# A change to a kernel

A Trainium2 kernel in raw Bass. Each change is traced through the code before it is run; then its result is given, and at the end why.

## The inputs

From the reference program:

~~~python
kernel_name = 'mk_conv_preact_d4_conv_nchw512_r2_b0df36'
~~~

The reference program's inputs, by name, type and shape:

~~~text
x: float32 [2, 256, 32, 32]
L0_conv_dw_w: float32 [256, 1, 3, 3]
L0_conv_dw_b: float32 [256]
L0_conv_ln_g: float32 [256]
L0_conv_ln_b: float32 [256]
L0_conv_off_w: float32 [256, 288]
L0_conv_off_b: float32 [288]
L0_conv_mask_w: float32 [256, 144]
L0_conv_mask_b: float32 [144]
L0_conv_in_w: float32 [256, 256]
L0_conv_in_b: float32 [256]
L0_conv_out_w: float32 [256, 256]
L0_conv_out_b: float32 [256]
L1_conv_w_pw1: float32 [512, 256]
L1_conv_w_pw2: float32 [256, 512]
L1_conv_star_scale: float32 [1]
L1_conv_star_bias: float32 [1]
L1_conv_rw_fc1_w: float32 [128, 256, 1, 1]
L1_conv_rw_fc1_b: float32 [128]
L1_conv_rw_conv_w: float32 [128, 128, 1, 1]
L1_conv_rw_conv_b: float32 [128]
L1_conv_rw_fc2_w: float32 [2048, 128, 1, 1]
L1_conv_rw_fc2_b: float32 [2048]
L1_conv_sp_fc1_w: float32 [128, 256, 3, 3]
L1_conv_sp_fc1_b: float32 [128]
L1_conv_sp_fc2_w: float32 [2048, 128, 3, 3]
L1_conv_sp_fc2_b: float32 [2048]
L1_conv_complex_weights: float32 [32, 17, 4, 2]
L1_conv_spatial_weights: float32 [32, 32, 4]
L2_conv_w_qkv: float32 [768, 256]
L2_conv_w_dw: float32 [768, 1, 5, 5]
L2_conv_w_pw: float32 [768, 8, 1, 1]
L2_conv_w_proj: float32 [256, 512]
L2_conv_bn_gamma: float32 [256]
L2_conv_bn_beta: float32 [256]
L2_conv_bn_mean: float32 [256]
L2_conv_bn_var: float32 [256]
L3_conv_dw_w: float32 [256, 1, 3, 3]
L3_conv_dw_b: float32 [256]
L3_conv_bn1_g: float32 [256]
L3_conv_bn1_b: float32 [256]
L3_conv_bn1_m: float32 [256]
L3_conv_bn1_v: float32 [256]
L3_conv_pw_w: float32 [256, 256, 1, 1]
L3_conv_pw_b: float32 [256]
L3_conv_bn2_g: float32 [256]
L3_conv_bn2_b: float32 [256]
L3_conv_bn2_m: float32 [256]
L3_conv_bn2_v: float32 [256]
~~~

## The kernel

This version passes the check below. Parts that the changes do not touch are left out, as marked.

~~~python
from contextlib import ExitStack
import numpy as np
import concourse.bass as bass
from concourse import mybir
F32 = mybir.dt.float32
I32 = mybir.dt.int32
BF16 = mybir.dt.bfloat16
ALU = mybir.AluOpType
ACT = mybir.ActivationFunctionType
AX = mybir.AxisListType
B, C, H, W = 2, 256, 32, 32
PIX = H * W
P = 128
HALVES = C // P
COLS = B * PIX
PAD = 2
HP = H + 2 * PAD
BANK = 512
CHUNKS = COLS // BANK
G, K2 = 16, 9
XX = W // 2
NOM = 3 * G * K2
GH = G // HALVES
CG = C // G
XG = XX * GH
NPT = K2 * XG
ND = 5
MED, NF = 2 * C, 4
KM = MED // P
WT = 8
TILES = B * WT
FILTER_PART = [0, 0, 0, 1, 1, 2]
ROUTE_PART = [0, 1, 2, 0, 1, 0]
# ... lines 34 to 49 stand in the diff
DW_THRESH, PW_THRESH = 4.0, 0.001
GN_EPS = 1e-5
PE_TAPS = {(1, 0): 3, (1, 1): 4}
DW_ACC = {(0, 0): 4, (1, 0): 0, (1, 1): 2}
DW_ORDER = [(0, 0), (1, 0), (1, 1)]
# ... lines 55 to 57 left out
REACH = H
PADDED = H + 2 * REACH
class Steps:
    def __init__(self, engine, sem):
        self.engine, self.sem, self.n = engine, sem, 0
    def add(self, ins):
        ins.then_inc(self.sem, 1)
        self.n += 1
        return self.n
    def link(self, ins):
        self.add(ins)
        self.engine.wait_ge(self.sem, self.n)
    def upto(self, n):
        self.engine.wait_ge(self.sem, n)
def channel_columns():
    names, at = {}, 0
# ... lines 74 to 80 left out
def mixer_kernel(nc, x_in, out, w, xpad_dram, general_dram):
    cv_at, cv_n = channel_columns()
    with ExitStack() as ctx:
        def sem(name):
            return ctx.enter_context(nc.semaphore(name))
        arena_words = 53000
        arena = ctx.enter_context(nc.sbuf_tensor("arena", [P, arena_words], F32))
        psum = ctx.enter_context(nc.psum_tensor("psum", [P, 8, BANK], F32))
        def words(at, n):
            assert at + n <= arena_words, (at, n)
            return arena[:, at:at + n]
# ... lines 92 to 95 left out
        X = take(HALVES * COLS).rearrange("p (h b q) -> p h b q", h=HALVES, b=B)
        Z = take(HALVES * B * HP * HP).rearrange("p (i y x) -> p i y x", y=HP, x=HP)
        z_base = HALVES * COLS
        ident = take(P)
        gmean = take(P)
        head_mask = take(P)
# ... lines 102 to 127 left out
        s_x_new = sem("x_updated")
# ... lines 129 to 222 left out
        s_uo = [sem(f"bounce_out_{b}") for b in range(B)]
        s_vi = [sem(f"bounce_in_{j}") for j in range(TILES)]
# ... lines 225 to 234 left out
        ya = [words(z_base + 512 * j, 512) for j in range(2)]
        yb = [words(z_base + 1024 + 512 * j, 512) for j in range(2)]
        y_w = [words(z_base + 2048 + 512 * j, 512) for j in range(2)]
        spec = [at.rearrange("p (a c) -> p a c", a=2) for at in
                (words(z_base + 3072, 1024), words(z_base + 4096, 1024), sr_act[:, 0:1024], sr_act[:, 1024:2048],
                 spare_spec)]
        NS = len(spec)
        o = L
        Zc2 = words(z_base, HALVES * COLS).rearrange("p (i q) -> p i q", q=PIX)
# ... lines 244 to 272 stand in the diff
        s_w2, s_w2b, s_bnv, s_bnsd, s_bn = sem("l2_weights_loaded"), sem("l2_late_weights"), sem("bn_var"), sem("bn_sd"), sem("bn_ready")
        s_qb, s_qkv, s_qp, s_qf = sem("qkv_border_zero"), sem("qkv"), sem("qkv_padded"), sem("qkv_flat")
# ... lines 275 to 304 stand in the diff
        s_tp = sem("tap_product")
        s_ta = sem("tap_product_added")
        def tap_view(t, a, b):
            dy, dx = divmod(a, 5)
            return padq[:, t, b, dy:dy + H, dx:dx + W]
        def filter_tap(eng, t, b, a):
            wt = col("dw2_w", t * K5 + a)
            if a == TENSOR_TAPS[t]:
# ... lines 313 to 319 stand in the diff
        tap3 = words(o, 9 * P).rearrange("p (a m) -> p a m", a=9); o += 9 * P
        h3 = words(o, HALVES * COLS).rearrange("p (i q) -> p i q", q=PIX); o += HALVES * COLS
        o3 = words(o, HALVES * COLS).rearrange("p (i q) -> p i q", q=PIX); o += HALVES * COLS
        pk = small[:, 424:440].rearrange("p (a i) -> p a i", a=4)
        tap3_tmp = [words(o + 1024 * j, 1024) for j in range(2)]; o += 2048
# ... lines 325 to 331 left out
        def filter3(eng, i, tap):
            dst = h3[:, i, :].rearrange("p (y x) -> p y x", y=H)
# ... lines 334 to 528 left out
        def _(pe):
# ... lines 530 to 716 left out
            for i in range(TILES + 1):
                if 2 <= i < TILES:
                    spatial_weight(i)
                if i >= 1:
# ... lines 721 to 724 left out
                    if n < 2:
                        pe.wait_ge(s_yb, TILES)
# ... lines 727 to 735 left out
                    if n % 4 == 3:
                        pe.wait_ge(s_o1e, n + 1)
                        pe.wait_ge(s_i2e, TILES)
                        for mh in range(HALVES):
                            j = n // 4 * 2 + mh
                            if j >= 4:
                                pe.wait_ge(s_x_new, 8 + j - 3)
# ... lines 743 to 750 left out
            for i in range(QKV_TILES * CHUNKS):
                t, c = Q_ORDER[i // CHUNKS], i % CHUNKS
                if i >= 4:
                    pe.wait_ge(s_qp, i - 3)
                    pe.wait_ge(s_qf, i - 3)
                for k in range(HALVES):
# ... lines 757 to 894 stand in the diff
            pe.wait_ge(s_taps, 2)
            for c in range(2):
                for tap in range(9):
                    dy, dx = divmod(tap, 3)
# ... lines 899 to 903 left out
            for b in range(B):
# ... lines 905 to 912 left out
        def _(dve):
            v = nc.vector
            me = Steps(dve, s_dve)
            def moments(chunks):
                for i, c in chunks:
                    n = me.add(v.bn_stats(st[:, i, c, :], X.rearrange("p h b q -> p (h b) q")[:, i, c * BANK:(c + 1) * BANK]))
                return n
# ... lines 920 to 1095 left out
            v.tensor_tensor(logits1, logits1, lg_max.unsqueeze(1).to_broadcast([P, NF, 16]), ALU.subtract).then_inc(s_rl, 1)
# ... lines 1097 to 1104 left out
            for g_, j in enumerate(ROUTE_PART):
                ins = v.tensor_copy(rparts[:, :, g_, :], rpart[j].rearrange("p f n -> p n f"))
                if g_ < PARTS - 1:
                    me.add(ins)
            ins.then_inc(s_rd, 1)
# ... lines 1110 to 1118 left out
            def update_x1(m):
                b, q = divmod(m, 2)
                for mh in range(HALVES):
                    j = 2 * m + mh
                    dve.wait_ge(s_p2, j + 1)
                    xv = X[:, mh, b].rearrange("p (j o) -> p o j", o=WT)[:, 4 * q:4 * q + 4, :]
                    v.tensor_tensor(xv, psum[:, 4 + j % 4, :].rearrange("p (o j) -> p o j", o=4), xv, ALU.add).then_inc(s_x_new, 1)
            for i in range(TILES):
                dve.wait_ge(s_sw, i + 1)
                v.tensor_tensor(xp[:, i, :], xp[:, i, :], psum[:, i % 2, :], ALU.mult).then_inc(s_xw, 1)
                if i % 4 == 1 and i >= 5:
                    update_x1(i // 4 - 1)
                if i == TILES - 2:
                    dve.wait_ge(s_x_new, 12)
                    moments([(0, 0), (0, 1), (2, 0), (2, 1)])
# ... lines 1134 to 1201 stand in the diff
            dve.wait_ge(s_zb, 3)
            def keep_flags(a_, i, data, thresh):
                me.link(v.tensor_reduce(pk[:, 2 * a_, i:i + 1], data, AX.X, ALU.max))
                me.link(v.tensor_scalar(pk[:, 2 * a_ + 1, i:i + 1], pk[:, 2 * a_, i:i + 1], thresh, None, ALU.is_ge))
                return pk[:, 2 * a_ + 1, i:i + 1]
# ... lines 1207 to 1210 left out
            for i in (0, 1):
                for tap in range(9):
# ... lines 1213 to 1216 left out
                    ins = filter3(v, i, tap)
                    if tap < 8:
                        tap_n = me.add(ins)
                    else:
                        ins.then_inc(s_dw3, 1)
# ... lines 1222 to 1229 left out
            for a_, i in enumerate((0, 2, 1, 3)):
                dve.wait_ge(s_o3, a_ + 1)
                keep = keep_flags(1, i, o3[:, i, :], PW_THRESH)
                xv = X.rearrange("p h b q -> p (h b) q")[:, i, :]
                v.scalar_tensor_tensor(xv, o3[:, i, :], keep, xv, ALU.mult, ALU.add).then_inc(s_x_new, 1)
        @block.scalar
        def _(act):
# ... lines 1237 to 1385 left out
            a.activation(route[:, 0:2, :], psum[0:PARTS * NF, 4:6, :], ACT.Copy).then_inc(s_rtc, 1)
            for i in range(TILES + 2):
                if i + NS < TILES:
                    copy_spectrum(i + NS)
                if i >= 2:
# ... lines 1391 to 1393 left out
                    if n == 0:
                        act.wait_ge(s_uo[0], 16 * WT)
                        act.wait_ge(s_uo[1], 16 * WT)
                    a.activation(U[b][:, t, :], psum[:, 6 + n % 2, :], ACT.Copy).then_inc(s_i2e, 1)
            for n in range(TILES):
                b, t = divmod(n, WT)
                act.wait_ge(s_o1, n + 1)
                if t == 0:
                    act.wait_ge(s_uo[b], 32 * WT)
                a.activation(OT[b][:, :, t, :], psum[:, 2 + n % 2, :].rearrange("p (k j) -> p k j", k=KM), ACT.Copy).then_inc(s_o1e, 1)
            group_norm(2, Zc2)
            made = [0]
            def tap_products(count):
                for n in range(made[0], min(count, len(pool_taps))):
                    t, tap, b = pool_taps[n]
                    act.wait_ge(s_qp, CHUNKS * (Q_ORDER.index(t) + 1))
                    if n >= 3:
                        act.wait_ge(s_ta, n - 2)
                    a.activation(tap_tmp(n).rearrange("p (y x) -> p y x", y=H), tap_view(t, tap, b), ACT.Copy,
                                 scale=col("dw2_w", t * K5 + tap)).then_inc(s_tp, 1)
                    made[0] = n + 1
            act.wait_ge(s_qb, 1)
            for i in range(QKV_TILES * CHUNKS):
                t, c = Q_ORDER[i // CHUNKS], i % CHUNKS
                b, yh = divmod(c, 2)
                act.wait_ge(s_qkv, i + 1)
                a.activation(padq[:, t, b, 2 + 16 * yh:18 + 16 * yh, 2:2 + W], psum[:, i % 4, :].rearrange("p (y x) -> p y x", y=16),
                             ACT.Copy).then_inc(s_qp, 1)
                dst = flat[t][:, c * BANK:(c + 1) * BANK]
                if t in (1, 3):
                    a.activation(dst, psum[:, i % 4, :], ACT.Copy).then_inc(s_qf, 1)
                elif t in (0, 2):
# ... lines 1426 to 1456 stand in the diff
                        ins = a.activation(dst, bank, ACT.Relu, accum_out=kacc[rows, 1, t // 2, q:q + 1])
# ... lines 1458 to 1482 stand in the diff
            ins.then_inc(s_taps, 1)
            group_norm(3, None)
            act.wait_ge(s_z, 12)
            act.wait_ge(s_zb, 3)
            def rectify(i):
                h = i // 2
                scale, bias = bn_inv[:, 2 + h:3 + h], bn_off[:, 2 + h:3 + h]
                if i == 2:
                    act.wait_ge(s_dwt, 3)
                    a.activation(h3[:, i, :].rearrange("p (c q) -> p c q", c=2), psum[:, 0:2, :], ACT.Relu, scale=scale, bias=bias).then_inc(s_h3, 1)
                else:
                    act.wait_ge(s_dw3, (1, 2, 0, 3)[i])
                    a.activation(h3[:, i, :], h3[:, i, :], ACT.Relu, scale=scale, bias=bias).then_inc(s_h3, 1)
            for tap in range(POOL_TAPS3):
                if tap >= 2:
                    act.wait_ge(s_dwa, L0_PRODUCTS + tap - 1)
                a.activation(tap3_tmp[tap % 2].rearrange("p (y x) -> p y x", y=H), tap3_view(3, tap),
                             ACT.Copy, scale=col("dw3_w", 9 + tap)).then_inc(s_dwp, 1)
# ... lines 1501 to 1504 left out
            for n, i in enumerate((0, 2, 1, 3)):
# ... lines 1506 to 1508 left out
                a.activation(o3[:, i, :].rearrange("p (c q) -> p c q", c=2), psum[:, bank:bank + 2, :], ACT.Relu,
                             scale=bn_inv[:, 4 + h:5 + h], bias=bn_off[:, 4 + h:5 + h]).then_inc(s_o3, 1)
        @block.gpsimd
        def _(pool):
# ... lines 1513 to 1523 left out
            for tap in range(9):
                pool.wait_ge(s_dwp, tap + 1)
                dst = x1cm[:, 0, PIX:2 * PIX]
# ... lines 1527 to 1544 left out
            for ky in range(3):
                for kx in range(3):
# ... lines 1547 to 1549 left out
                    ins = g.tensor_tensor(window, window, wk1.rearrange("p (i j g) -> p i j g", i=3, j=3), ALU.add)
# ... lines 1551 to 1581 left out
            pool.wait_ge(s_x_new, 16)
            borders = padq.rearrange("p t b y x -> p (t b) y x")
            g.memset(borders[:, :, 0:2, :], 0.0)
            g.memset(borders[:, :, 2 + H:, :], 0.0)
            g.memset(borders[:, :, 2:2 + H, 0:2], 0.0)
            g.memset(borders[:, :, 2:2 + H, 2 + W:], 0.0).then_inc(s_qb, 1)
            me.link(g.memset(denw, 0.0))
            pool.wait_ge(s_w2b, 64)
            for half in range(2):
                rows = y_rows(half)
                me.link(g.tensor_tensor(pwm[rows], pwm[rows], head_mask[rows, HALF * half:HALF * half + HALF].unsqueeze(1).to_broadcast([HALF, QKV_TILES, HALF]), ALU.mult))
            def tap_matrices(t):
# ... lines 1594 to 1628 stand in the diff
                pool.wait_ge(s_dwp, L0_PRODUCTS + tap + 1)
                if tap == 0:
                    g.tensor_copy(h3[:, 3, :], tap3_tmp[0]).then_inc(s_dwa, 1)
                else:
                    pool.wait_ge(s_dwa, L0_PRODUCTS + tap)
                    g.tensor_tensor(h3[:, 3, :], h3[:, 3, :], tap3_tmp[tap % 2], ALU.add).then_inc(s_dwa, 1)
def host_arrays(**i):
    at, n = channel_columns()
    cv = np.zeros((P, n), np.float32)
    def put(name, a):
        a = np.asarray(a, np.float32).reshape(-1, P, *np.shape(a)[1:]).reshape(-1, P, int(np.prod(np.shape(a)[1:]) or 1))
        lo, hi = at[name]
        cv[:, lo:hi] = a.transpose(1, 0, 2).reshape(P, hi - lo)
    put("dw0_w", i["L0_conv_dw_w"].reshape(C, 9))
    for name, src in (("dw0_b", "dw_b"), ("ln_g", "ln_g"), ("ln_b", "ln_b"), ("out_b", "out_b")):
# ... lines 1644 to 1650 left out
    part = np.repeat(FILTER_PART, NF)
# ... lines 1652 to 1667 left out
    bias = np.stack([i["L1_conv_rw_fc2_b"]] * 2 + [i["L1_conv_sp_fc2_b"]] * 2)
# ... lines 1669 to 1688 left out
    for gr in range(2):
# ... lines 1690 to 1698 left out
    rows = []
# ... lines 1700 to 1712 left out
        for j, (ky, part) in enumerate(comps[t]):
# ... lines 1714 to 1718 left out
    rows = dft_rows()
# ... lines 1720 to 1736 left out
    for n, (ky, kx, part) in enumerate(dft_rows()):
# ... lines 1738 to 1744 left out
def kernel(**inputs):
# ... lines 1746 to 1755 left out
    aps["bounce"] = nc.dram_tensor("bounce", (2, B, P, WT, MED), F32).ap()
# ... lines 1757 to 1759 left out
~~~

## The check

Each version is built for the chip and then run in the instruction-level simulator with its race detector on. The run must end, and the outputs must be finite and agree with the reference within bounds. A version can fail by a data race, a semaphore race, a deadlock, NaN or inf, wrong values, a read of memory that it has not written, or a refusal by the build. The simulator fills memory that was never written with NaN and refuses most reads of bytes that still belong to an earlier tile.

## Change 1, to the kernel above

~~~diff
--- before.py
+++ after.py
@@ -34,16 +34,18 @@
 PARTS = len(FILTER_PART)
 QKV_TILES = 6
 K5 = 25
-TENSOR_TAPS = [10, 10, 10, 10, 6, 6]
+TENSOR_TAPS = [8, 4, 8, 4, 8, 8]
 HALF = P // 2
 QUARTERS = [(0, 0, 0), (1, 0, 1), (0, 1, 1), (1, 1, 0)]
-Y_UNITS = [(0, 0), (0, 1), (2, 0), (2, 1), (4, 0), (4, 1), (1, 0), (1, 1), (3, 0), (5, 0), (5, 1), (3, 1)]
-SETS_WITH_KV, SETS_PER_NUMERATOR = 10, 4
-WEIGH_AT, WEIGH_LOCAL_AT = 16, 60
-MASK_AT, INVERT_AT = 50, 52
-DIVIDE_AT, DIVIDE_EVERY = 57, 4
-UNITS_DUE = [1, 4, 6]
-PRODUCTS_BEFORE = [30, 30, 30, 50, 54, 58, 64, 70, 75, 76, 76, 76]
+Y_UNITS = [(t, b) for b in range(B) for t in (0, 2, 4, 1, 3, 5)]
+REST_WITHIN = [0, 5, 5, 1, 1, 5, 5, 5, 5, 1, 1, 0]
+SETS_WITH_KV, SETS_PER_PAIR = 8, 6
+WEIGH_AT, WEIGH_LOCAL_AT = 18, 46
+MASK_AT = [60, 97]
+INVERT_AT = [63, 99]
+WEIGH_QUERIES_AT = [67, 73, 79, 85, 102, 106]
+UPDATE_AT = [110, 113, 117, 120]
+PRODUCTS_BEFORE = [31, 34, 39, 42, 45, 54, 63, 71, 76, 84, 84, 84]
 EARLY_PRODUCTS = 14
 QROW = H + 4
 ATT_EPS = 1e-15
@@ -244,29 +246,27 @@
         spare_tmp = words(z_base + HALVES * COLS, 1024)
         rden = words(z_base + HALVES * COLS, BANK)
         qkvw = words(o, 2 * 768).rearrange("p (k c) -> p k c", k=2)
-        num_s = [words(at, BANK) for at in (o, o + BANK)]; o += 1536
-        num_s1 = num_s + [words(z_base + BANK * j, BANK) for j in range(6)]
+        o += 1536
         pwm = words(o, QKV_TILES * HALF).rearrange("p (t m) -> p t m", t=QKV_TILES); o += QKV_TILES * HALF
-        EARLY_MATRICES, LATE_MATRIX = [0, 2, 4, 1, 5], 3
-        pwt_at = {LATE_MATRIX: z_base + 3 * PIX}
-        for t in EARLY_MATRICES:
-            pwt_at[t] = o
+        MATRIX_ORDER = [0, 1, 2, 3, 4, 5]
+        pwt = []
+        for t in range(QKV_TILES):
+            pwt.append(words(o, TENSOR_TAPS[t] * HALF).rearrange("p (a m) -> p a m", m=HALF))
             o += TENSOR_TAPS[t] * HALF
-        pwt = [words(pwt_at[t], TENSOR_TAPS[t] * HALF).rearrange("p (a m) -> p a m", m=HALF) for t in range(QKV_TILES)]
         projw = words(o, 1024).rearrange("p (k c) -> p k c", k=4); o += 1024
         head_cols = words(o, 32); o += 32
         head_rows = words(o, 2 * P).rearrange("p (g m) -> p g m", g=2); o += 2 * P
         vkm = words(o, 1024).rearrange("p (s b g m) -> p s b g m", s=2, b=B, g=2); o += 1024
         denw = words(o, 256).rearrange("p (s b g m) -> p s b g m", s=2, b=B, g=2); o += 256
         turned = [words(o + 512 * j, 512) for j in range(2)]
-        proj_s = turned; o += 1024
+        o += 1024
         padq_at = o
         padq = words(o, QKV_TILES * B * QROW * QROW).rearrange("p (t b y x) -> p t b y x", t=QKV_TILES, b=B, y=QROW); o += QKV_TILES * B * QROW * QROW
         flat = [words(o + COLS * t, COLS) for t in range(QKV_TILES)]; o += QKV_TILES * COLS
-        tile_pad = B * QROW * QROW
-        local = [words(o, COLS), flat[0], words(o + COLS, COLS), flat[1], words(o + 2 * COLS, COLS),
-                 words(padq_at, COLS)]; o += 3 * COLS
-        att = [flat[2], flat[3], words(padq_at + 2 * tile_pad, COLS), words(padq_at + 3 * tile_pad, COLS)]
+        local_at = o; o += 3 * COLS
+        local = [[words(local_at + PIX * t, PIX) for t in range(QKV_TILES)],
+                 [flat[0][:, 0:PIX], flat[1][:, 0:PIX], flat[0][:, PIX:], flat[1][:, PIX:], flat[3][:, 0:PIX], flat[3][:, PIX:]]]
+        merged = flat[2].rearrange("p (s b g m) -> p s b g m", s=2, b=B, g=2)
         kacc = small[:, 370:386].rearrange("p (s g c) -> p s g c", s=2, g=2)
         ksum = small[:, 386:394].rearrange("p (s g b) -> p s g b", s=2, g=2)
         bnv, bnsd, bn_inv, bnt, bn_off = (small[:, 394 + 6 * j:400 + 6 * j] for j in range(5))
@@ -275,30 +275,38 @@
         s_dnw = sem("denominator_weights")
         s_pwm = sem("tap_matrices_ready")
         s_tr, s_trc, s_vk, s_vkm = sem("kv_turned"), sem("kv_turned_copied"), sem("vk"), sem("vk_masked")
-        s_den, s_rc, s_num, s_rb, s_ns, s_att = (sem("denominators"), sem("denominators_inverted"), sem("numerators"),
-                                                 sem("inverse_spread"), sem("numerators_copied"), sem("attended"))
+        s_den, s_rc, s_mg, s_mgc, s_rb, s_att = (sem("denominators"), sem("denominators_inverted"), sem("projection_merged"),
+                                                 sem("projection_merged_copied"), sem("inverse_spread"), sem("queries_weighted"))
         s_dwd, s_yq, s_yqe = sem("filtered_by_dve"), sem("local_qkv"), sem("local_qkv_copied")
-        s_pj, s_pje = sem("proj"), sem("proj_scaled")
-        Q_ORDER = [0, 4, 1, 2, 3, 5]
+        s_pj, s_xoff = sem("proj"), sem("bn_offsets_added")
+        Q_ORDER = [0, 1, 3, 2, 4, 5]
         ACC_BANK = 6
         filter_acc = psum[:, ACC_BANK:ACC_BANK + 2, :].rearrange("p t (y x) -> p (t y) x", x=W)
-        DEN_BANK = 1
+        def den_bank(part):
+            return 0 if part else 1
+        def turned_bank(n):
+            return 4 + n % 2 if n < TILES else 0
         def vk_sum(src, b):
-            return psum[:, 6 + b, 0:2 * P] if src else psum[:, 0, 2 * P * b:2 * P * (b + 1)]
+            return psum[:, 1, 0:2 * P] if src else psum[:, 0, 2 * P * b:2 * P * (b + 1)]
         sets_before = [sum(TENSOR_TAPS[t] for t, b in Y_UNITS[:n]) for n in range(len(Y_UNITS) + 1)]
         def y_banks(n):
             return (2, 3) if n % 2 == 0 else (4, 5)
         def y_rows(half):
             return slice(HALF * half, HALF * half + HALF)
-        def num_bank(n):
-            return 1 if n < 8 else 2 + n % 2
+        def merged_bank(m):
+            return (0, 1, 1, 1)[m]
         def spread_bank(n):
-            return 0 if n < 8 else 4 + n % 2
-        ATTEND_ORDER = [(b, c, gr) for b in range(B) for c in range(2) for gr in range(2)]
-        POOL_TILES = [4, 5]
-        DVE_TILES = [0, 2, 1, 3]
-        pool_taps = [(t, a, b) for t in POOL_TILES for a in range(TENSOR_TAPS[t], K5) for b in range(B)]
-        early_tmp = [local[2][:, 0:PIX], local[2][:, PIX:COLS], spare_tmp]
+            return (6, 7, 0, 1)[n - 12] if n >= 12 else n % 2
+        def proj_bank(i):
+            return (0, 1, 0, 1, 2, 3, 4, 5)[i]
+        ATTEND = [(src, b, c, gr) for src in range(2) for b in range(B) for gr in range(2) for c in range(2)]
+        def queries(src, b, gr):
+            return local[b][4 + gr] if src else flat[4 + gr][:, b * PIX:(b + 1) * PIX]
+        POOL_TILES = [1, 3]
+        DVE_TILES = [0, 2, 4, 5]
+        DVE_UNITS = [(t, b) for b in range(B) for t in DVE_TILES]
+        pool_taps = [(t, a, b) for b in range(B) for a in range(TENSOR_TAPS[POOL_TILES[0]], K5) for t in POOL_TILES]
+        early_tmp = [local[0][4], local[0][5], spare_tmp]
         late_tmp = [Zc2[:, j, :] for j in range(3)]
         def tap_tmp(n):
             return (early_tmp if n < EARLY_PRODUCTS else late_tmp)[n % 3]
@@ -313,7 +321,7 @@
                 return eng.tensor_scalar(filter_acc, tap_view(t, a, b), wt, None, ALU.mult)
             dst = filter_acc
             if a == K5 - 1:
-                dst = local[t][:, b * PIX:(b + 1) * PIX].rearrange("p (y x) -> p y x", y=H)
+                dst = local[b][t].rearrange("p (y x) -> p y x", y=H)
             return eng.scalar_tensor_tensor(dst, tap_view(t, a, b), wt, filter_acc, ALU.mult, ALU.add)
         o = L
         pw3w = words(o, 512).rearrange("p (k c) -> p k c", k=2); o += 512
@@ -757,138 +765,167 @@
                     m = pe.matmul(psum[:, i % 4, :], qkvw[:, k, t * P:(t + 1) * P], z2[:, k, c * BANK:(c + 1) * BANK],
                                   start=(k == 0), stop=(k == 1))
                 m.then_inc(s_qkv, 1)
-            def key_value_products(src):
-                for i in range(TILES + 1):
-                    if i < TILES:
-                        b, t = divmod(i, WT)
-                        n = src * TILES + i
-                        if n >= 2:
-                            pe.wait_ge(s_trc, n - 1)
-                        for u in range(4):
-                            m = pe.transpose(psum[:, 4 + n % 2, u * P:(u + 1) * P], (local if src else flat)[u][:, i * P:(i + 1) * P], ident)
-                        m.then_inc(s_tr, 1)
-                        if src == 0 and i < SETS_WITH_KV:
-                            local_set(i)
-                    if i >= 1:
-                        b, t = divmod(i - 1, WT)
-                        n = src * TILES + i - 1
-                        pe.wait_ge(s_trc, n + 1)
-                        for gr in range(2):
-                            tk, tv = 2 * gr, 2 * gr + 1
-                            opens = t == 0 and gr == 0 and (src == 1 or b == 0)
-                            m = pe.matmul(vk_sum(src, b)[:, gr * P:(gr + 1) * P], turned[n % 2][:, tk * P:(tk + 1) * P],
-                                          turned[n % 2][:, tv * P:(tv + 1) * P], start=opens, stop=(t == WT - 1),
-                                          skip_group_check=True)
-                        m.then_inc(s_vk, 1)
-            def denominators(src, queries):
-                pe.wait_ge(s_dnw, src + 1)
+            def key_value_step(n):
+                src, b, t = n // TILES, n % TILES // WT, n % WT
+                if n >= TILES:
+                    pe.wait_ge(s_trc, n)
+                elif n >= 2:
+                    pe.wait_ge(s_trc, n - 1)
+                for u in range(4):
+                    part = local[b][u][:, t * P:(t + 1) * P] if src else flat[u][:, n * P:(n + 1) * P]
+                    m = pe.transpose(psum[:, turned_bank(n), u * P:(u + 1) * P], part, ident)
+                m.then_inc(s_tr, 1)
+            def key_value_product(n):
+                src, b, t = n // TILES, n % TILES // WT, n % WT
+                pe.wait_ge(s_trc, n + 1)
                 for gr in range(2):
-                    for b in range(B):
+                    tk, tv = 2 * gr, 2 * gr + 1
+                    opens = t == 0 and gr == 0 and (src == 1 or b == 0)
+                    m = pe.matmul(vk_sum(src, b)[:, gr * P:(gr + 1) * P], turned[n % 2][:, tv * P:(tv + 1) * P],
+                                  turned[n % 2][:, tk * P:(tk + 1) * P], start=opens, stop=(t == WT - 1),
+                                  skip_group_check=True)
+                m.then_inc(s_vk, 1)
+            def denominators(part):
+                src, batches = (0, range(B)) if part == 0 else (1, [part - 1])
+                pe.wait_ge(s_dnw, part + 1)
+                for gr in range(2):
+                    for b in batches:
                         for c in range(2):
                             j = 2 * b + c
-                            m = pe.matmul(psum[32 * j:32 * j + 32, DEN_BANK, :], denw[:, src, b, gr, :],
-                                          queries[gr][:, b * PIX + c * BANK:b * PIX + (c + 1) * BANK], start=(gr == 0), stop=(gr == 1))
+                            m = pe.matmul(psum[32 * j:32 * j + 32, den_bank(part), :], denw[:, src, b, gr, :],
+                                          queries(src, b, gr)[:, c * BANK:(c + 1) * BANK], start=(gr == 0), stop=(gr == 1))
                 m.then_inc(s_den, 1)
-            def numerator(src, queries, s_):
-                b, c, gr = ATTEND_ORDER[s_]
-                n = 8 * src + s_
-                if src == 0 and s_ == 0:
+            def merge_projection(m):
+                src, b = divmod(m, 2)
+                pe.wait_ge(s_vkm, m + 1)
+                for gr in range(2):
+                    ins = pe.matmul(psum[:, merged_bank(m), gr * C:(gr + 1) * C], vkm[:, src, b, gr, :], projw[:, 2 * src + gr, :],
+                                    start=(gr == 0), stop=True, skip_group_check=True)
+                ins.then_inc(s_mg, 1)
+            def spread_pair(n):
+                if n == 0:
+                    pe.wait_ge(s_vkm, 2)
                     pe.wait_ge(s_rc, 1)
-                elif src == 0:
-                    pe.wait_ge(s_ns, n)
-                else:
-                    pe.wait_ge(s_ns, n - 1)
-                pe.matmul(psum[:, num_bank(n), :], vkm[:, src, b, gr, :], queries[gr][:, b * PIX + c * BANK:b * PIX + (c + 1) * BANK],
-                          start=True, stop=True).then_inc(s_num, 1)
-            def spread(src, s_):
-                b, c, gr = ATTEND_ORDER[s_]
-                n, j = 8 * src + s_, 2 * b + c
-                if s_ == 0:
-                    pe.wait_ge(s_rc, src + 1)
-                if src == 0 and s_:
+                elif n < 8:
                     pe.wait_ge(s_att, n)
-                elif src:
-                    pe.wait_ge(s_att, n - 1)
-                pe.matmul(psum[:, spread_bank(n), :], head_rows[32 * j:32 * j + 32, gr, :],
-                          rden[32 * j:32 * j + 32, :], start=True, stop=True).then_inc(s_rb, 1)
+                elif n == 8:
+                    pe.wait_ge(s_rc, 2)
+                    pe.wait_ge(s_mgc, 3)
+                elif n == 10:
+                    pe.wait_ge(s_att, 10)
+                elif n == 12:
+                    pe.wait_ge(s_rc, 3)
+                for n in (n, n + 1):
+                    src, b, c, gr = ATTEND[n]
+                    j = 2 * b + c
+                    pe.matmul(psum[:, spread_bank(n), :], head_rows[32 * j:32 * j + 32, gr, :],
+                              rden[32 * j:32 * j + 32, :], start=True, stop=True).then_inc(s_rb, 1)
             def local_set(i):
                 n = next(n for n in range(len(Y_UNITS)) if i < sets_before[n + 1])
                 (t, b), tap = Y_UNITS[n], i - sets_before[n]
                 if tap == 0:
-                    pe.wait_ge(s_pwm, (EARLY_MATRICES + [LATE_MATRIX]).index(t) + 1)
+                    pe.wait_ge(s_pwm, MATRIX_ORDER.index(t) + 1)
                     if n >= 2:
                         pe.wait_ge(s_yqe, n - 1)
                     elif n == 1:
                         pe.wait_ge(s_trc, TILES)
+                if tap == REST_WITHIN[n] and n >= 1:
+                    local_rest(n - 1)
                 dy, dx = divmod(tap, 5)
                 for c, half, to in QUARTERS:
                     rows, y0 = y_rows(half), dy + 16 * c
                     pe.matmul(psum[y_rows(to), y_banks(n)[half], :], pwt[t][rows, tap, :], padq[rows, t, b, y0:y0 + 16, dx:dx + W],
                               start=(tap == 0), stop=False)
-                if tap == TENSOR_TAPS[t] - 1 and n >= 1:
-                    local_rest(n - 1)
+            def local_sets(lo, hi):
+                for i in range(lo, hi):
+                    local_set(i)
+                return hi
             def local_rest(n):
                 t, b = Y_UNITS[n]
                 if t in POOL_TILES:
-                    pe.wait_ge(s_ta, len([p for p in pool_taps if p[0] <= t]))
+                    pe.wait_ge(s_ta, len([p for p in pool_taps if p[2] <= b]))
                 else:
-                    pe.wait_ge(s_dwd, 2 * DVE_TILES.index(t) + b + 1)
+                    pe.wait_ge(s_dwd, DVE_UNITS.index((t, b)) + 1)
                 for c, half, to in QUARTERS:
                     rows = y_rows(half)
                     m = pe.matmul(psum[y_rows(to), y_banks(n)[half], :], pwm[rows, t, :],
-                                  local[t][rows, b * PIX + c * BANK:b * PIX + (c + 1) * BANK], start=False, stop=True)
+                                  local[b][t][rows, c * BANK:(c + 1) * BANK], start=False, stop=True)
                 m.then_inc(s_yq, 1)
+            def project(i, ks):
+                b, c, mh = i // 4, i // 2 % 2, i % 2
+                if i in (2, 3):
+                    pe.wait_ge(s_x_new, 16 + i - 1)
+                for k in ks:
+                    src, gr = divmod(k, 2)
+                    m = pe.matmul(psum[:, proj_bank(i), :], merged[:, src, b, gr, mh * P:(mh + 1) * P],
+                                  queries(src, b, gr)[:, c * BANK:(c + 1) * BANK], start=(k == 0), stop=(k == 3))
+                if 3 in ks:
+                    m.then_inc(s_pj, 1)
             pe.wait_ge(s_qf, 24)
             pe.wait_ge(s_qp, 24)
             pe.wait_ge(s_w2b, 64)
-            key_value_products(0)
-            denominators(0, flat[4:6])
-            done = SETS_WITH_KV
-            for s_ in range(8):
-                if s_ == 0:
-                    for i in range(4):
-                        local_set(done + i)
-                    done += 4
-                    pe.wait_ge(s_vkm, 2)
-                numerator(0, flat[4:6], s_)
-                spread(0, s_)
-                for i in range(SETS_PER_NUMERATOR):
-                    local_set(done + i)
-                done += SETS_PER_NUMERATOR
-            for i in range(done, sets_before[-1]):
-                local_set(i)
-            local_rest(len(Y_UNITS) - 1)
+            sets = 0
+            for n in range(TILES):
+                key_value_step(n)
+                if n < SETS_WITH_KV:
+                    sets = local_sets(sets, sets + 1)
+                if n >= 1:
+                    key_value_product(n - 1)
+            key_value_product(TILES - 1)
+            denominators(0)
+            sets = local_sets(sets, sets + 7)
+            for n in range(0, 8, 2):
+                spread_pair(n)
+                sets = local_sets(sets, sets + SETS_PER_PAIR)
+            pe.wait_ge(s_att, 8)
+            merge_projection(0)
+            merge_projection(1)
+            sets = local_sets(sets, sets_before[6] + 2)
+            pe.wait_ge(s_yqe, 5)
+            pe.wait_ge(s_mgc, 2)
+            for n in range(TILES, TILES + WT):
+                key_value_step(n)
+                sets = local_sets(sets, sets + 1)
+                if n > TILES:
+                    key_value_product(n - 1)
+            key_value_product(TILES + WT - 1)
+            pe.wait_ge(s_yqe, 6)
+            denominators(1)
+            sets = local_sets(sets, sets + 2)
+            merge_projection(2)
+            sets = local_sets(sets, sets + 3)
+            for n in (8, 10):
+                spread_pair(n)
+                sets = local_sets(sets, sets + 3)
+            pe.wait_ge(s_att, 12)
+            for i in range(4):
+                project(i, range(4))
+                sets = local_sets(sets, sets + 1)
+            sets = local_sets(sets, sets_before[11] + 3)
+            pe.wait_ge(s_yqe, 11)
+            pe.wait_ge(s_x_new, 20)
+            for n in range(TILES + WT, 2 * TILES):
+                key_value_step(n)
+                if sets < sets_before[12]:
+                    sets = local_sets(sets, sets + 1)
+                if n > TILES + WT:
+                    key_value_product(n - 1)
+            key_value_product(2 * TILES - 1)
+            merge_projection(3)
+            local_rest(11)
+            for i in (4, 5):
+                project(i, (0, 1))
             pe.wait_ge(s_yqe, 12)
-            denominators(1, local[4:6])
-            key_value_products(1)
-            pe.wait_ge(s_vkm, 4)
-            for s_ in range(8):
-                numerator(1, local[4:6], s_)
-            def spread_pair(c):
-                for s_ in (2 * c, 2 * c + 1):
-                    spread(1, s_)
-            def project(c, ks):
+            denominators(2)
+            for i in (6, 7):
+                project(i, (0, 1))
+            pe.wait_ge(s_mgc, 4)
+            spread_pair(12)
+            spread_pair(14)
+            for c in range(2):
+                pe.wait_ge(s_att, 14 + 2 * c)
                 for mh in range(HALVES):
-                    i = 2 * c + mh
-                    if 0 in ks and i >= 4:
-                        pe.wait_ge(s_pje, i - 3)
-                    for k in ks:
-                        m = pe.matmul(psum[:, i % 4, :], projw[:, k, mh * P:(mh + 1) * P], att[k][:, c * BANK:(c + 1) * BANK],
-                                      start=(k == 0), stop=(k == 3))
-                    if 3 in ks:
-                        m.then_inc(s_pj, 1)
-            pe.wait_ge(s_rc, 2)
-            project(0, (0, 1))
-            spread_pair(0)
-            pe.wait_ge(s_ns, 16)
-            project(1, (0, 1))
-            for c in range(4):
-                if c < 3:
-                    spread_pair(c + 1)
-                pe.wait_ge(s_att, 8 + 2 * (c + 1))
-                project(c, (2, 3))
-                if 1 <= c < 3:
-                    project(c + 1, (0, 1))
+                    project(4 + 2 * c + mh, (2, 3))
             group_means(3)
             pe.wait_ge(s_z, 12)
             pe.wait_ge(s_zb, 3)
@@ -1134,68 +1171,78 @@
             update_x1(3)
             dve.wait_ge(s_x_new, 16)
             group_norm(2, [(1, 0), (1, 1), (3, 0), (3, 1)])
-            def mask_products(src):
-                for b in range(B):
-                    dve.wait_ge(s_vk, src * TILES + WT * (b + 1) if src else TILES)
-                    v.tensor_tensor(vkm[:, src, b], vk_sum(src, b).rearrange("p (g m) -> p g m", g=2),
-                                    head_mask.unsqueeze(1).to_broadcast([P, 2, P]), ALU.mult).then_inc(s_vkm, 1)
-            def invert_denominators(src):
-                den = psum[:, DEN_BANK, :]
-                dve.wait_ge(s_den, src + 1)
-                if src == 0:
+            def mask_products(n):
+                src, b = divmod(n, 2)
+                dve.wait_ge(s_vk, src * TILES + WT * (b + 1) if src else TILES)
+                v.tensor_tensor(vkm[:, src, b], vk_sum(src, b).rearrange("p (g m) -> p g m", g=2),
+                                head_mask.unsqueeze(1).to_broadcast([P, 2, P]), ALU.mult).then_inc(s_vkm, 1)
+            def invert_denominators(part):
+                rows = slice(0, P) if part == 0 else y_rows(part - 1)
+                den = psum[rows, den_bank(part), :]
+                dve.wait_ge(s_den, part + 1)
+                if part == 0:
                     dve.wait_ge(s_ta, EARLY_PRODUCTS)
                 me.link(v.tensor_scalar(den, den, ATT_EPS, None, ALU.add))
-                v.reciprocal(rden, den).then_inc(s_rc, 1)
-            def divide(src, s_):
-                b, c, gr = ATTEND_ORDER[s_]
-                n = 8 * src + s_
-                dve.wait_ge(s_ns, n + 1)
+                v.reciprocal(rden[rows], den).then_inc(s_rc, 1)
+            def weigh_queries(n):
+                src, b, c, gr = ATTEND[n]
                 dve.wait_ge(s_rb, n + 1)
-                v.tensor_tensor(att[2 * src + gr][:, b * PIX + c * BANK:b * PIX + (c + 1) * BANK], (num_s1 if src else num_s)[s_ % (8 if src else 2)],
-                                psum[:, spread_bank(n), :], ALU.mult).then_inc(s_att, 1)
+                q = queries(src, b, gr)[:, c * BANK:(c + 1) * BANK]
+                v.tensor_tensor(q, q, psum[:, spread_bank(n), :], ALU.mult).then_inc(s_att, 1)
+            def update_x2(i):
+                b, c, mh = i // 4, i // 2 % 2, i % 2
+                if i == 0:
+                    dve.wait_ge(s_bn, 1)
+                    dve.wait_ge(s_xoff, 4)
+                dve.wait_ge(s_pj, i + 1)
+                xv = X[:, mh, b, c * BANK:(c + 1) * BANK]
+                v.scalar_tensor_tensor(xv, psum[:, proj_bank(i), :], bn_inv[:, mh:mh + 1], xv, ALU.mult, ALU.add).then_inc(s_x_new, 1)
+            def moments2(b, c):
+                dve.wait_ge(s_x_new, 16 + 4 * b + 2 * c + 2)
+                moments([(b, c), (2 + b, c)])
             done = 0
-            for t in DVE_TILES:
-                for b in range(B):
-                    dve.wait_ge(s_qp, CHUNKS * Q_ORDER.index(t) + 2 * (b + 1))
-                    for tap in range(TENSOR_TAPS[t], K5):
-                        if tap > TENSOR_TAPS[t]:
-                            me.upto(tap_n)
-                        elif (t, b) != (DVE_TILES[0], 0):
-                            dve.wait_ge(s_dwd, 2 * DVE_TILES.index(t) + b)
-                        if tap == K5 - 1 and t == 2:
-                            dve.wait_ge(s_ta, EARLY_PRODUCTS)
-                        if tap == K5 - 1 and t in (1, 3):
-                            dve.wait_ge(s_tr, TILES)
-                        ins = filter_tap(v, t, b, tap)
-                        if tap < K5 - 1:
-                            tap_n = me.add(ins)
-                        else:
-                            ins.then_inc(s_dwd, 1)
-                        if done == MASK_AT:
-                            mask_products(0)
-                        if done == INVERT_AT:
-                            invert_denominators(0)
-                        for s_ in range(8):
-                            if done == DIVIDE_AT + DIVIDE_EVERY * s_:
-                                divide(0, s_)
-                        done += 1
-            invert_denominators(1)
-            mask_products(1)
-            for j in range(5):
-                if j < 4:
-                    for s_ in (2 * j, 2 * j + 1):
-                        divide(1, s_)
-                if j >= 2:
-                    b, q = divmod(j - 2, 2)
-                    dve.wait_ge(s_x_new, 16 + 2 * (j - 1))
-                    moments([(b, q), (2 + b, q)])
-                if j >= 1:
-                    b, q = divmod(j - 1, 2)
-                    for mh in range(HALVES):
-                        i = 2 * (j - 1) + mh
-                        dve.wait_ge(s_pje, i + 1)
-                        xv = X[:, mh, b, q * BANK:(q + 1) * BANK]
-                        v.tensor_tensor(xv, xv, proj_s[i % 2], ALU.add).then_inc(s_x_new, 1)
+            for u, (t, b) in enumerate(DVE_UNITS):
+                dve.wait_ge(s_qp, CHUNKS * Q_ORDER.index(t) + 2 * (b + 1))
+                for tap in range(TENSOR_TAPS[t], K5):
+                    if tap > TENSOR_TAPS[t]:
+                        me.upto(tap_n)
+                    elif u:
+                        dve.wait_ge(s_dwd, u)
+                    if tap == K5 - 1 and (t, b) == (4, 0):
+                        dve.wait_ge(s_ta, EARLY_PRODUCTS)
+                    if tap == K5 - 1 and b == 1:
+                        dve.wait_ge(s_tr, TILES)
+                    ins = filter_tap(v, t, b, tap)
+                    if tap < K5 - 1:
+                        tap_n = me.add(ins)
+                    else:
+                        ins.then_inc(s_dwd, 1)
+                    if done == MASK_AT[0]:
+                        mask_products(0)
+                        mask_products(1)
+                    if done == MASK_AT[1]:
+                        mask_products(2)
+                    for part in range(2):
+                        if done == INVERT_AT[part]:
+                            invert_denominators(part)
+                    for pair in range(6):
+                        if done == WEIGH_QUERIES_AT[pair]:
+                            weigh_queries(2 * pair)
+                            weigh_queries(2 * pair + 1)
+                    for i in range(4):
+                        if done == UPDATE_AT[i]:
+                            update_x2(i)
+                            if i % 2:
+                                moments2(0, i // 2)
+                    done += 1
+            mask_products(3)
+            invert_denominators(2)
+            for n in (12, 14, 13, 15):
+                weigh_queries(n)
+            for i in range(4, 8):
+                update_x2(i)
+                if i == 5:
+                    moments2(1, 0)
             dve.wait_ge(s_x_new, 24)
             group_norm(3, [(1, 1), (3, 1)])
             dve.wait_ge(s_z, 12)
@@ -1426,31 +1473,24 @@
                     a.activation(dst, psum[:, i % 4, :], ACT.Relu, accum_out=kacc[:, 0, t // 2, c:c + 1]).then_inc(s_qf, 1)
                 else:
                     a.activation(dst, psum[:, i % 4, :], ACT.Relu).then_inc(s_qf, 1)
-                if i >= 9:
-                    tap_products(min(i - 8, EARLY_PRODUCTS))
-            def copy_turned(src, made):
-                for i in range(TILES):
-                    n = src * TILES + i
+                if i >= 12:
+                    tap_products(i - 11)
+            def copy_turned(lo, hi, made):
+                for n in range(lo, hi):
                     act.wait_ge(s_tr, n + 1)
                     if n >= 2:
                         act.wait_ge(s_vk, n - 1)
-                    a.activation(turned[n % 2], psum[:, 4 + n % 2, :], ACT.Copy).then_inc(s_trc, 1)
-                    if src == 0:
-                        tap_products(made + i)
-            def copy_numerators(src, which=range(8)):
-                for s_ in which:
-                    n = 8 * src + s_
-                    act.wait_ge(s_num, n + 1)
-                    if src == 0 and s_ >= 2:
-                        act.wait_ge(s_att, s_ - 1)
-                    a.activation((num_s1[s_] if src else num_s[s_ % 2]), psum[:, num_bank(n), :], ACT.Copy).then_inc(s_ns, 1)
+                    a.activation(turned[n % 2], psum[:, turned_bank(n), :], ACT.Copy).then_inc(s_trc, 1)
+                    tap_products(made + n - lo)
+                    if n == TILES + 5:
+                        copy_local(5)
             def copy_local(n):
                 t, b = Y_UNITS[n]
                 act.wait_ge(s_yq, n + 1)
                 for c, half, to in QUARTERS:
                     bank = psum[y_rows(to), y_banks(n)[half], :]
                     rows, q = y_rows(half), 2 * b + c
-                    dst = local[t][rows, q * BANK:(q + 1) * BANK]
+                    dst = local[b][t][rows, c * BANK:(c + 1) * BANK]
                     if t in (1, 3):
                         ins = a.activation(dst, bank, ACT.Copy)
                     elif t in (0, 2):
@@ -1458,25 +1498,32 @@
                     else:
                         ins = a.activation(dst, bank, ACT.Relu)
                 ins.then_inc(s_yqe, 1)
-            copy_turned(0, 15)
-            for s_ in range(8):
-                copy_numerators(0, [s_])
-                if s_ in UNITS_DUE:
-                    copy_local(UNITS_DUE.index(s_))
-                tap_products(31 + 3 * s_)
-            for n in range(len(UNITS_DUE), len(Y_UNITS)):
+            def add_offset(i):
+                h = i // 2
+                xv = X.rearrange("p h b q -> p (h b) q")[:, i]
+                a.activation(xv, xv, ACT.Identity, bias=bn_off[:, h:h + 1]).then_inc(s_xoff, 1)
+            def copy_merged(m):
+                act.wait_ge(s_mg, m + 1)
+                a.activation(merged[:, m // 2, m % 2].rearrange("p g m -> p (g m)"), psum[:, merged_bank(m), :], ACT.Copy).then_inc(s_mgc, 1)
+            copy_turned(0, TILES, 13)
+            for n in range(5):
                 tap_products(PRODUCTS_BEFORE[n])
                 copy_local(n)
-            copy_turned(1, 0)
-            copy_numerators(1)
             act.wait_ge(s_bn, 1)
-            act.wait_ge(s_vk, 2 * TILES)
-            for i in range(8):
-                mh = i % 2
-                act.wait_ge(s_pj, i + 1)
-                if i >= 2:
-                    act.wait_ge(s_x_new, 16 + i - 1)
-                a.activation(proj_s[i % 2], psum[:, i % 4, :], ACT.Identity, scale=bn_inv[:, mh:mh + 1], bias=bn_off[:, mh:mh + 1]).then_inc(s_pje, 1)
+            for i in range(4):
+                add_offset(i)
+                tap_products(PRODUCTS_BEFORE[4] + i)
+            copy_merged(0)
+            copy_merged(1)
+            copy_turned(TILES, TILES + WT, 50)
+            tap_products(59)
+            copy_merged(2)
+            for n in range(6, 11):
+                tap_products(PRODUCTS_BEFORE[n])
+                copy_local(n)
+            copy_turned(TILES + WT, 2 * TILES, 84)
+            copy_merged(3)
+            copy_local(11)
             act.wait_ge(s_x_new, 24)
             for tap in range(9):
                 ins = a.activation(tap3[:, tap, :], ident, ACT.Copy, scale=col("dw3_w", 9 + tap))
@@ -1594,35 +1641,34 @@
                 taps = TENSOR_TAPS[t]
                 return g.tensor_tensor(pwt[t], pwm[:, t, :].unsqueeze(1).to_broadcast([P, taps, HALF]),
                                        col("dw2_w", t * K5, taps).unsqueeze(2).to_broadcast([P, taps, HALF]), ALU.mult)
-            def denominator_weights(src):
-                me.link(g.tensor_tensor(ksum[:, src], kacc[:, src, :, 0:4:2], kacc[:, src, :, 1:4:2], ALU.add))
+            def denominator_weights(src, lo, hi):
+                me.link(g.tensor_tensor(ksum[:, src, :, lo:hi], kacc[:, src, :, 2 * lo:2 * hi:2], kacc[:, src, :, 2 * lo + 1:2 * hi:2], ALU.add))
                 for gr in range(2):
-                    ins = g.tensor_tensor(denw[:, src, :, gr, 16 * gr:16 * gr + 16], head_cols[:, 0:16].unsqueeze(1).to_broadcast([P, B, 16]),
-                                          ksum[:, src, gr, :].unsqueeze(2).to_broadcast([P, B, 16]), ALU.mult)
+                    ins = g.tensor_tensor(denw[:, src, lo:hi, gr, 16 * gr:16 * gr + 16], head_cols[:, 0:16].unsqueeze(1).to_broadcast([P, hi - lo, 16]),
+                                          ksum[:, src, gr, lo:hi].unsqueeze(2).to_broadcast([P, hi - lo, 16]), ALU.mult)
                     if gr == 0:
                         me.add(ins)
                 ins.then_inc(s_dnw, 1)
-            for t in EARLY_MATRICES:
+            for t in MATRIX_ORDER:
                 tap_matrices(t).then_inc(s_pwm, 1)
             for n, (t, tap, b) in enumerate(pool_taps):
-                if tap == TENSOR_TAPS[t] and t == 5:
-                    pool.wait_ge(s_yq, 2)
+                if tap == TENSOR_TAPS[t] and b == 1:
+                    pool.wait_ge(s_tr, TILES)
                 if n == WEIGH_AT:
                     pool.wait_ge(s_qf, CHUNKS * (Q_ORDER.index(2) + 1))
-                    denominator_weights(0)
-                if n == WEIGH_AT + 4:
-                    pool.wait_ge(s_qkv, QKV_TILES * CHUNKS)
-                    tap_matrices(LATE_MATRIX).then_inc(s_pwm, 1)
+                    denominator_weights(0, 0, 2)
                 if n == WEIGH_LOCAL_AT:
-                    pool.wait_ge(s_yqe, Y_UNITS.index((2, 1)) + 1)
-                    denominator_weights(1)
+                    pool.wait_ge(s_yqe, 2)
+                    denominator_weights(1, 0, 1)
                 pool.wait_ge(s_tp, n + 1)
-                dst = local[t][:, b * PIX:(b + 1) * PIX]
+                dst = local[b][t]
                 if tap == TENSOR_TAPS[t]:
                     g.tensor_copy(dst, tap_tmp(n)).then_inc(s_ta, 1)
                 else:
                     pool.wait_ge(s_ta, n - 1)
                     g.tensor_tensor(dst, dst, tap_tmp(n), ALU.add).then_inc(s_ta, 1)
+            pool.wait_ge(s_yqe, 8)
+            denominator_weights(1, 1, 2)
             pool.wait_ge(s_x_new, 24)
             zero_border().then_inc(s_zb, 1)
             for tap in range(POOL_TAPS3):
~~~

### Trace

1. Hunks in order.
 - Constants: new TENSOR_TAPS, Y_UNITS (batch-major), REST_WITHIN and schedule points.
 - Buffers: pwt has six matrices in `o`, `local` is per batch, and `merged` lies on flat[2].
 - Semaphores and banks: s_mg, s_mgc, s_xoff; den_bank, turned_bank, vk_sum, merged_bank, spread_bank, proj_bank.
 - filter_tap destination is `local[b][t]`.
 - PE: key/value steps, merged projection, query spreading, projection.
 - DVE: masks, inverses, weighing, X updates.
 - ACT: copies, add_offset, copy_merged.
 - Pool: matrices, products, denominator weights per batch.

2. Space. The old early matrices held 10+10+6+10+6 = 42 taps; the new six hold 8+4+8+4+8+8 = 40. At 64 words a tap, later buffers move down 128 words. `local` still takes 3*COLS = 6*PIX. No growth.

3. Unit table. sets_before = 0, 8, 16, 24, 28, 32, 40, 48, 56, 64, 68, 72, 80. Units 0 to 5 are t = 0,2,4,1,3,5 of batch 0 and units 6 to 11 the same of batch 1. pool_taps has 21*2 = 42 per batch, 84 in all, so s_ta 42 and 84 are reachable.

4. Does PE stall on its first half? Steps 0..15 issue sets 0..7, then sets 8..14. Set 8 waits s_trc 16, since turned banks 4,5 become unit 1's banks. Set 13 is rest(0), needing s_dwd 1. spread_pair(0) waits s_vkm 2 and s_rc 1, which DVE gives at taps 60 and 63; those need s_vk 16 and s_den 1, already issued. The next pairs wait s_att 2, 4, 6; DVE weighs at 67, 73, 79, 85, and on the way needs s_tr 16. Set 29 is rest(3), s_ta 42: ACT emits 42 products before copy_local(3), and copy_local(2) needs only set 25. Set 40 waits s_yqe 5, from copy_local(4) after rest(4) at set 37. No cycle.

5. Middle: steps 16..23 with sets 42..49. Set 45 (n=19) is rest(5), s_dwd 4, given at DVE tap 67. Set 48 (n=22) waits s_yqe 6, while ACT runs copy_local(5) inside copy_turned after n = 21. Copy 21 needs s_tr 22 and s_vk 20, and product 19 was issued at n=20. Its products reach 55, and Pool's PE-linked waits so far include s_tr 16 at n=42,43 and s_yqe 2 at n=46. That closes.

6. Late: set 53 needs s_dwd 5; pair 8 needs s_rc 2 (tap 99) and s_mgc 3, which follows merge_projection(2) after mask 2 at tap 97. Set 56 needs s_yqe 7. project(2) waits s_x_new 17 from update_x2(0) at tap 110, which needs s_pj 1, already issued; project(3) waits 18. Set 64 waits s_yqe 8, set 65 s_dwd 7 (tap 118), and update 117 in between needs s_pj 3, issued before. Set 69 needs s_ta 84, emitted before copy_local(9). Set 72 needs s_yqe 10. The last steps then wait s_yqe 11 and s_x_new 20 (tap 120). copy_merged(3) precedes copy_local(11) on ACT; PE issues merge_projection(3) and rest(11) before it waits s_yqe 12. The schedule runs through.

7. Bank 0 history: vk of source 0, spreads 0/2/4/6, merge 0, turned 16..23, den(1), spreads 8/10, projects 0/2, turned 24..31, den(2), spread 14. Handoffs: s_vkm 2, s_att counts, `s_att, 8`, s_mgc 2, s_trc 24 in key_value_product(23), s_rc 2, `s_att, 12`, s_x_new 17 then 20, s_trc 32, s_rc 3. Each reader finishes before the next writer.

8. Bank 1: den(0), odd spreads, merge 1, vk b=0, merge 2, spreads 9/11, projects 1/3, vk b=1, merge 3, spread 15. These close through s_rc 1, `s_att, 8`, s_mgc 2, s_vkm 3, s_mgc 3, `s_att, 12`, s_x_new 18/20, s_vkm 4, s_mgc 4. Source 1 reopens for each batch by `src == 1`; gr=1 then finds clear bits and overwrites, as the Trainium skill's PSUM page describes for a bank and quadrant.

9. Banks 2 to 7. Projects 4,5 take 2,3 after s_yqe 11 (unit 10 is even); projects 6,7 take 4,5 after s_yqe 12. Spreads 12,13 take 6,7, the filter accumulator, whose last use is s_dwd 8, waited in local_rest(11). Ordered.

10. Does a batch-1 destination overwrite live flat data? local[1] lies on flat 0, 1, 3, whose last readers are transposes 0..15. DVE waits `s_tr, TILES` at tap 24 with b == 1; Pool waits it at both first batch-1 taps. merged on flat[2] is written after s_mg, which follows those transposes. Early temporaries lie in local[0][4], local[0][5] and spare_tmp; (4,0) and invert part 0 wait s_ta 14, and (5,0) follows (4,0) through s_dwd. Late temporaries begin after ACT waited s_qkv 24.

11. In-place query weighing: den(0) reads flat[4:6] unweighed and s_rc follows s_den, so DVE writes later. For local queries, den(1) and den(2) are waited the same way through s_rc and s_rb. rden halves: part 1 rewrites rows 0..63, used by b=0 (j = 0,1); part 2 rows 64..127, j = 2,3. y_rows(part - 1) matches.

12. Values. vk is now [v, k] because tv is stationary; the merge sums over v, giving [k, c]; project sums over k against weighted queries. The head mask is applied before. Weighing per head commutes, assuming the unprinted head_rows maps each head to its own channels as before. The last weighings run 12, 14, 13, 15: for c=0 entries 12 and 14 complete s_att 14, for c=1 the count is 16. merged needs copies 0,2 for batch 0 (s_mgc 3) and 1,3 for batch 1 (s_mgc 4).

13. X: add_offset adds bn_off once to each of four slices after s_bn; the z readers of X ended before s_qkv 24. DVE waits s_xoff 4, then adds psum times bn_inv. Moments cover (0,0), (0,1), (1,0) in updates and (1,1) in group_norm(3), with waits 18, 20, 22, 24. The s_bn producer is in left-out lines; none of the diffed loops hold it, so waiting earlier on ACT has nothing printed against it.

14. Pool weights: `2 * lo:2 * hi:2` with lo=1 selects columns 2, and the companion slice column 3. s_yqe 2 covers units (0,0),(2,0); s_yqe 8 covers (0,1),(2,1). The final `pool.wait_ge(s_yqe, 8)` follows all 84 products, which are not blocked by it. Correct rows.

15. Forecast: no fault stands on the printed lines. The riskiest new access is the shared use of banks 0 and 1 across source-1 steps and projections, closed by `pe.wait_ge(s_x_new, 20)` and the s_mgc and s_rc waits. The remaining doubt is the left-out lines, such as weight loads into addresses shifted 128 words. A pass is expected.

Verdict before the run: it passes the check (chance of passing: 84 in 100).

### Result

The version passed the check. It also gave the right result on a Trainium2 chip.

## Why change 1 passed

A near version deadlocked:

~~~text
DeadlockException: Deadlock detected!
simulate(): machine quiescent with 56 timeline(s) still parked — deadlock:
  core 0 I-225: parked on SemWait { wait: SyncWait { sync_type: semaphore, id: 111, ant_name: Some("x_updated"), wait_mode: sem_ge_imm, wait_value: Some(24), wait_reg: None }, receive_overhead_ns: 0 }
  core 0 I-2473: parked on SemWait { wait: SyncWait { sync_type: semaphore, id: 248, ant_name: Some("tap_product_added"), wait_mode: sem_ge_imm, wait_value: Some(42), wait_reg: None }, receive_overhead_ns: 29 }
[cut]
~~~

From that version to this one:

~~~diff
--- before.py
+++ after.py
@@ -46,5 +46,5 @@
 WEIGH_QUERIES_AT = [67, 73, 79, 85, 102, 106]
 UPDATE_AT = [110, 113, 117, 120]
-PRODUCTS_BEFORE = [31, 34, 39, 41, 45, 54, 63, 71, 76, 84, 84, 84]
+PRODUCTS_BEFORE = [31, 34, 39, 42, 45, 54, 63, 71, 76, 84, 84, 84]
 EARLY_PRODUCTS = 14
 QROW = H + 4
~~~

The easiest break is the cross-engine count at unit 3, `(1, 0)`. Its final matmuls in `local_rest(3)` wait `pe.wait_ge(s_ta, len([p for p in pool_taps if p[2] <= b]))`. With `TENSOR_TAPS` 4 for tiles 1 and 3 that is 21 × 2 = 42. Pool reaches 42 only after `pool.wait_ge(s_tp, n + 1)` has seen 42 products from ACT. ACT runs in order: `tap_products(PRODUCTS_BEFORE[n])`, then `copy_local(n)`, which waits `s_yq` at n + 1. So `PRODUCTS_BEFORE[3] = 42` puts the 42nd product ahead of the copy that waits for `local_rest(3)`.

The near version has 41 there. ACT stops in `copy_local(3)` on `s_yq` 4, PE waits for `s_ta` 42, and Pool waits for the 42nd product, which ACT would make only afterwards. The message prints this wait: `tap_product_added` with value 42 (I-2473, likely PE's). The `x_updated` 24 wait is likely a downstream victim. The rule comes from the code: on an in-order queue, a producer must be issued before a wait that depends on it. The same count for batch 1 is 84, met by `PRODUCTS_BEFORE[9]` before `copy_local(9)`.

The trace in hindsight. The forecast was right. Step 4 decided it: "Set 29 is rest(3), s_ta 42: ACT emits 42 products before copy_local(3)", which is the near version's fault closed exactly. Step 6 closes the twin at 84. Step 13 partly rested on left-out lines: the producer of `s_bn` and the earlier readers of X. Step 12 assumed the unprinted layout of `head_rows`, and step 15 left weight loads at shifted addresses open; the pass, with the right result on a chip, settles these for the inputs tested.

To carry over. When a change reorders units or moves taps between engines, recount each cumulative wait (here 42 and 84) and check that the in-order producer issues that many before its own wait on the consumer's result.
